# A change to a kernel

A Trainium2 kernel in Tile. Each change is traced through the code before it is run; then its result is given, and at the end why.

## The inputs

The reference program's inputs, by name, type and shape:

~~~text
x: float32 [64, 64, 256]
cond_1024: float32 [64, 256]
L0_cond_conv_b: float32 [256]
L0_cond_Wp: float32 [256, 128]
L0_cond_bp: float32 [128]
L0_cond_Ws: float32 [256, 64]
L0_cond_bs: float32 [64]
L0_cond_A_log: float32 [64]
L0_cond_dt_log: float32 [64]
L0_cond_Wo: float32 [64, 256]
L0_cond_bo: float32 [256]
L0_attn_query_proj: float32 [16, 16, 256]
L0_attn_key_proj: float32 [16, 16, 256]
L0_attn_value_proj: float32 [16, 64, 256]
L0_attn_output_proj: float32 [256, 16, 64]
L0_cond2_weight: float32 [256, 256]
L0_ffn_norm1_w: float32 [256]
L0_ffn_w1: float32 [1024, 256]
L0_ffn_act_scale: float32 [1]
L0_ffn_act_bias: float32 [1]
L0_ffn_norm2_w: float32 [1024]
L0_ffn_w2: float32 [256, 1024]
L1_cond_Wx: float32 [256, 256]
L1_cond_Wh: float32 [256, 256]
L1_cond_b: float32 [256]
L1_attn_W_in: float32 [256, 1024]
L1_attn_W_conv: float32 [512, 1, 4]
L1_attn_b_conv: float32 [512]
L1_attn_W_xproj: float32 [512, 48]
L1_attn_W_dt: float32 [16, 512]
L1_attn_b_dt: float32 [512]
L1_attn_A_log: float32 [512, 16]
L1_attn_D: float32 [512]
L1_attn_W_out: float32 [512, 256]
L1_cond2_W_router: float32 [8, 512]
L1_cond2_router_bias: float32 [8]
L1_cond2_s_w1: float32 [2, 512, 256]
L1_cond2_s_w3: float32 [2, 512, 256]
L1_cond2_s_w2: float32 [2, 256, 512]
L1_cond2_r_w1: float32 [8, 256, 256]
L1_cond2_r_w2: float32 [8, 256, 256]
L1_ffn_Wg: float32 [8, 256]
L1_ffn_W1: float32 [8, 704, 256]
L1_ffn_W2: float32 [8, 704, 256]
L1_ffn_W3: float32 [8, 256, 704]
~~~

## The kernel

This version passes the check below. Parts that the changes do not touch are left out, as marked.

~~~python
import math
from collections import deque
from contextlib import ExitStack, contextmanager
from itertools import chain, cycle, islice, repeat
from types import SimpleNamespace
import concourse.bass as bass
import concourse.tile as tile
from concourse import mybir
from concourse.bass import ts
from concourse.masks import make_identity
from concourse._compat import with_exitstack
F32 = mybir.dt.float32
# ... lines 13 to 16 left out
AX = mybir.AxisListType
PSUM = bass.MemoryType.PSUM
P = 128
B, L, D = 64, 64, 256
NT = B * L
CH = 512
NCH = NT // CH
KD = D // P
CB = CH // L
# ... lines 26 to 28 left out
def setup(ctx, tc, a):
    nc = tc.nc
    g = SimpleNamespace(nc=nc, tc=tc, a=a)
    const = ctx.enter_context(tc.tile_pool(name="const", bufs=1))
    g.ident = const.tile([P, P], F32, name="ident")
    make_identity(nc, g.ident)
    g.identb = const.tile([P, P], BF16, name="identb")
    make_identity(nc, g.identb)
    g.ones = const.tile([P, 1], F32, name="one")
# ... lines 38 to 46 left out
def banks(g):
    stack = ExitStack()
    g.psum, g.tag = stack.enter_context(g.tc.tile_pool(name="psum", bufs=4, space=PSUM)), None
# ... lines 50 to 52 left out
    before = g.psum
    with g.tc.tile_pool(name="pairs", bufs=2, space=PSUM) as g.psum:
# ... lines 55 to 63 left out
    nc.scalar.activation(t1, t1, AF.Exp, scale=-1.0)
# ... lines 65 to 91 left out
    w.col = pool.tile([P, 5], F32, name="col")
    for h in range(2):
        r = slice(h * N, (h + 1) * N)
        for i, src in enumerate((a["bp"][0:N], a["bp"][N : 2 * N], a["bs"], a["A_log"], a["dt_log"])):
            nc.sync.dma_start(w.col[r, i : i + 1], column(src))
    return w
def conditioned_scan(g, keep, loads, between):
# ... lines 99 to 102 left out
    with tc.tile_pool(name="cv", bufs=1) as cvp:
        cv = cvp.tile([P, B, P], F32, name="cv")
        with tc.tile_pool(name="toeplitz", bufs=1) as tp:
# ... lines 106 to 125 left out
        with tc.tile_pool(name="scan", bufs=1) as sp, tc.tile_pool(name="conv", bufs=2) as cp2:
# ... lines 127 to 165 left out
                t2 = cp2.tile([P, CB, L], F32, name="t2")
# ... lines 167 to 171 left out
def attention_loads(g, pool, raw):
# ... lines 173 to 175 left out
    HK, HV = w.H * w.K, w.H * w.V
    w.raw = raw.tile([P, KD, 2 * HK + HV], F32, name="Wraw")
    for src, n0 in ((a["WqT"], 0), (a["WkT"], HK), (a["WvT"], 2 * HK)):
# ... lines 179 to 187 left out
def attention_weights(g, pool, raw, w):
    nc, a = g.nc, g.a
    HK, HV = w.H * w.K, w.H * w.V
# ... lines 191 to 195 left out
    W, Wo, bo = w.raw, w.Wo, w.bo
    ps = bank(g)
# ... lines 198 to 200 left out
    ps = bank(g)
# ... lines 202 to 204 left out
    ps = bank(g, (P, HV // P, L))
# ... lines 206 to 209 left out
    ps = bank(g)
# ... lines 211 to 214 left out
    some = raw.tile([P, KD + 1], F32, name="some")
    nc.vector.tensor_scalar(some[:, :KD], bo, 0.0, None, ALU.not_equal)
    nc.vector.tensor_reduce(some[:, KD:], some[:, :KD], AX.X, ALU.add)
    ps = bank(g)
# ... lines 219 to 236 left out
def value_weights(g, w, v, out, scale=1.0):
    nc = g.nc
    for i in range(0, w.H // 2, 2):
        ps = bank(g, (P, 2, D), tag="acc")
# ... lines 241 to 250 left out
    rows = p_keys.tile([P, NT // CH, 2, P], F32, name="keys")
# ... lines 252 to 256 left out
        ps = bank(g, (P, 2, 2, P), tag="acc")
# ... lines 258 to 261 left out
    (some,) = nc.values_load_multi_w_load_instructions(wa.any, min_val=0, max_val=D)[1]
    with tc.If(some > 0), tc.tile_pool(name="bias", bufs=1) as kp, pairs_of_banks(g):
# ... lines 264 to 267 left out
        made = iter((lambda: value_weights(g, wa, bv, c, 1.0 / L),))
# ... lines 269 to 279 left out
def project(g, wa, cs2, u, v, part):
    nc = g.nc
    UT = CH // 2
    HK = wa.H * wa.K
# ... lines 284 to 286 left out
    ps = [bank(g, (P, 2, UT)) for _ in range(2)]
# ... lines 288 to 304 left out
def attend(g, wa, cs2, units, keys, M, beside, last):
    nc, tc = g.nc, g.tc
    H = wa.H
    HK = H * wa.K
    UT = CH // 2
# ... lines 310 to 313 left out
    with (
        tc.tile_pool(name="at2", bufs=2) as p2,
        tc.tile_pool(name="at3", bufs=3) as p3,
    ):
# ... lines 318 to 371 left out
        for u in range(NU):
            now, nxt = SimpleNamespace(**vars(units[u % 2])), units[(u + 1) % 2]
            now.o = p2.tile([P, H // 2, 2, UT], F32, name="oT")
# ... lines 375 to 387 left out
        for _ in chain.from_iterable(out):
# ... lines 389 to 407 left out
def ternary(g, pool, w, ones, name):
# ... lines 409 to 412 left out
    def pieces():
# ... lines 414 to 429 left out
    w.w1q, w.m1, one = ternary(g, pool, w.w1, ones, "w1")
    w.w2q, w.m2, two = ternary(g, pool, w.w2, ones, "w2")
# ... lines 432 to 441 left out
        ps = bank(g)
# ... lines 443 to 446 left out
def ffn0(g, w):
# ... lines 448 to 454 left out
    with (
        tc.tile_pool(name="f1", bufs=1) as p1,
        tc.tile_pool(name="f2", bufs=2) as p2,
        tc.tile_pool(name="f3", bufs=3) as p3,
    ):
        w1q, m1, w2q, m2, ys, d = w.w1q, w.m1, w.w2q, w.m2, w.ys, w.d
# ... lines 461 to 570 left out
def rnn(g, w, hs):
    nc = g.nc
    xv = g.xT.rearrange("p k (b t) -> p k b t", t=L)
    TB = 4
    order = lambda ins: g.tc.stamp_issue_order_token(ins.ins, "recurrence")
    def ahead(t0, ps):
        for o in range(KD):
            for k in range(KD):
                ins = nc.tensor.matmul(
# ... lines 580 to 584 left out
                    skip_group_check=True,
# ... lines 586 to 589 left out
    now = banks_()
    for _ in ahead(0, now):
        pass
    for t0 in range(0, L, TB):
        after = banks_()
        pieces = ahead(t0 + TB, after) if t0 + TB < L else iter(())
        for t in range(t0, t0 + TB):
            for k in range(KD):
                prev = hs[:, k, :, t - 1] if t else g.condT[:, k, :]
                for o in range(KD):
                    ins = nc.tensor.matmul(
                        now[o][:, t - t0, :],
# ... lines 602 to 605 left out
                        skip_group_check=True,
                    )
                    order(ins)
            for o in range(KD):
# ... lines 610 to 615 stand in the diff
    w.I = a["m_xproj"].shape[0]
    w.S = a["m_A_log"].shape[1]
    w.R = a["m_W_dt"].shape[0]
    w.NI = w.I // P
    w.Win = pool.tile([P, KD, 2 * w.I], F32, name="Win")
    nc.sync.dma_start(w.Win, a["m_W_in"].rearrange("(k p) n -> p k n", p=P))
    w.Wxp = pool.tile([P, w.NI, w.R + 2 * w.S], F32, name="Wxp")
    nc.sync.dma_start(w.Wxp, a["m_xproj"].rearrange("(k p) n -> p k n", p=P))
    w.Wdt = pool.tile([w.R, w.I], F32, name="Wdt")
    nc.sync.dma_start(w.Wdt, a["m_W_dt"])
    w.Wout = pool.tile([P, w.NI, D], F32, name="mWout")
    nc.sync.dma_start(w.Wout, a["m_W_out"].rearrange("(k p) n -> p k n", p=P))
    w.taps = pool.tile([P, w.NI, 4], F32, name="taps")
    nc.sync.dma_start(w.taps, a["m_conv_w"].rearrange("(k p) n -> p k n", p=P))
# ... lines 630 to 637 stand in the diff
    nc, tc = g.nc, g.tc
    NI, S, R = w.NI, w.S, w.R
# ... lines 640 to 686 stand in the diff
                    nc.tensor.matmul(ps, w.Win[:, k, ts(i, P)], hs2[:, k, tok], start=(k == 0), stop=(k == KD - 1))
                    if k == 0:
                        yield MID
                acc = v.xc[:, i, :]
                nc.scalar.activation(acc, ps, AF.Identity, bias=w.col[:, 0, i : i + 1], scale=w.taps[:, i, 3:4])
                for s in range(1, 4):
                    to = seq(acc)[:, :, s:]
                    nc.vector.scalar_tensor_tensor(
                        to, seq(ps)[:, :, : L - s], w.taps[:, i, 3 - s : 4 - s], to, ALU.mult, ALU.add
                    )
                yield
            nc.scalar.activation(v.xc, v.xc, AF.Silu)
            yield
            ps = one()
            for i in range(NI):
                nc.tensor.matmul(ps[:W, :], w.Wxp[:, i, :], v.xc[:, i, :], start=(i == 0), stop=(i == NI - 1))
                if i < NI - 1:
                    yield MID
            nc.scalar.copy(v.dbc, ps[:W, :])
            v.B = tc.dram_tile((S, CH), F32, name=f"B{c}")
            nc.sync.dma_start(v.B, v.dbc[R : R + S, :])
            r = slice(C0, W)
            nc.scalar.copy(v.parts[32 : 32 + S, :], ps[r, :])
            nc.vector.tensor_sub(ps[r, :], ps[r, :], v.parts[32 : 32 + S, :])
            nc.scalar.copy(v.parts[0:S, :], ps[r, :])
# ... lines 712 to 721 stand in the diff
                    nc.scalar.activation(z[:, i, :], ps, AF.Relu, bias=w.col[:, 1, i0 + i : i0 + i + 1])
# ... lines 723 to 738 stand in the diff
            v.sz.append(sz)
            for i in range(PI):
                ps = one()
                for k in range(KD):
                    nc.tensor.matmul(ps, w.Win[:, k, ts(NI + i0 + i, P)], hs2[:, k, ts(c, CH)], start=(k == 0), stop=(k == KD - 1))
                    if k == 0:
                        yield MID
                nc.scalar.copy(sz[:, i, :], ps)
                if i < PI - 1:
# ... lines 748 to 839 stand in the diff
                mid = None
# ... lines 841 to 878 stand in the diff
HR = TR // 2
NHT = NE
EARLY = 8
assert EARLY * TR <= NT - NE * (TR - 1)
def top2_masks(g, pool, sel, rank, n, first_rank):
# ... lines 884 to 887 left out
    rk = rank.unsqueeze(1).to_broadcast([P, n, NE])
    wide = lambda t: t.unsqueeze(2).to_broadcast([P, n, NE])
    for i, to in enumerate((first, second)):
        nc.vector.tensor_reduce(m, sel, AX.X, ALU.max)
        nc.vector.tensor_tensor(to, sel, wide(m), ALU.is_equal)
# ... lines 893 to 915 left out
        rows = NE * chunks * CH
# ... lines 917 to 921 left out
def packed(g):
    nc, tc, a = g.nc, g.tc, g.a
    H = a["moe_r1"].shape[1] // NE
    moe = tc.dram_tile((NE, P, KD * H + H // P * D), F32, name="moe_w")
    HID = a["ffn1_W1"].shape[2]
# ... lines 927 to 929 left out
    ffn1 = tc.dram_tile((NE, P, KD * 2 * HID + (full + 1) * D), F32, name="ffn1_w")
    for e in range(NE):
# ... lines 932 to 942 left out
        src = a["ffn1_W1"][e].rearrange("(k p) n -> p k n", p=P)
        nc.sync.dma_start(w12[:, :, :HID], src)
        src = a["ffn1_W2"][e].rearrange("(k p) n -> p k n", p=P)
# ... lines 946 to 952 left out
class Routing:
    def __init__(self, g, pool, x, name, chunks, lots):
        nc = g.nc
        self.g, self.x, self.name = g, x, name
        self.c0, n = chunks
        self.reg, self.ntl, self.ntt = n * CH, 2 * n * CH // TR, n * TT
        self.sent, self.made = [], []
        self.taken = None
        self.y = g.tc.dram_tile((2 * NT + 2 * TR * (self.ntl + NHT), D), F32, name=f"{name}_y")
        tile = lambda shape, dt, n: pool.tile(shape, dt, name=f"{name}_{n}")
        self.before = tile([P, P], BF16, "before")
        self.ones = tile([P, P], BF16, "onesb")
        nc.gpsimd.memset(self.ones, 1.0)
        nc.gpsimd.affine_select(
            out=self.before, in_=self.ones, compare_op=ALU.is_gt, fill=0.0, base=0, pattern=[[1, P]], channel_multiplier=-1
        )
        self.region = tile([P, NE], F32, "region")
        self.rank = tile([P, NE], F32, "rank")
        for e in range(NE):
            nc.gpsimd.memset(self.region[:, e : e + 1], float(e * self.reg))
            nc.gpsimd.memset(self.rank[:, e : e + 1], float(NE - e))
        self.number = tile([P, self.ntt], F32, "number")
        nc.gpsimd.iota(
            self.number, [[2 * P, self.ntt]], base=0, channel_multiplier=2, allow_small_or_imprecise_dtypes=True
        )
        self.seen = tile([P, NE], F32, "seen")
        nc.gpsimd.memset(self.seen, 0.0)
        self.goes_on = {}
        for n in lots:
            t = self.goes_on[n] = tile([P, NE, n], F32, f"goes_on{n}")
            nc.gpsimd.memset(t, 1.0)
            nc.gpsimd.memset(t[:, :, 0:1], 0.0)
        self.row = tile([P, 2, self.ntt], mybir.dt.int32, "row")
    def choose(self, t0, sel, tags, work):
# ... lines 987 to 995 left out
        upto = work.tile([P, NE, n], F32, name="upto")
        flat = lambda t: t.rearrange("p e t -> p (e t)")
        by = lambda t: t.rearrange("p t e -> p e t")
# ... lines 999 to 1005 left out
        ps = bank(self.g, (P, n, NE))
        nc.tensor.matmul(ps, self.before, both, start=True, stop=False)
        nc.tensor.matmul(ps, self.ones, front, start=False, stop=True)
        at = work.tile([P, n, NE], F32, name="at")
        nc.vector.tensor_tensor(at, ps, wide(self.region), ALU.add)
        rowf = work.tile([P, 2, n], F32, name="rowf")
        for j in range(2):
            to = work.tile([P, n, NE], F32, name="to")
# ... lines 1014 to 1028 left out
    def send(self, c, rows):
        c -= self.c0
        for t in range(TT):
            for j in range(2):
                to = self.row[:, j, c * TT + t : c * TT + t + 1]
                i = self.g.nc.gpsimd.indirect_dma_start(
                    out=self.x, out_offset=bass.IndirectOffsetOnAxis(ap=to, axis=0), in_=rows[:, t, :], in_offset=None
                )
                self.free(i.ins, "in", self.sent)
            yield
    def read(self, out, row, n, sent=None):
# ... lines 1040 to 1042 left out
        self.after(i.ins, sent or self.sent)
    def give(self, to, y):
        i = self.g.nc.gpsimd.indirect_dma_start(
            out=self.y, out_offset=bass.IndirectOffsetOnAxis(ap=to, axis=0), in_=y, in_offset=None
        )
        self.free(i.ins, "out", self.made)
    def fetch(self, c, rows):
        c -= self.c0
        src = self.y[c * 2 * CH : (c + 1) * 2 * CH, :].rearrange("(t p j) d -> p t j d", p=P, j=2)
        i = self.g.nc.sync.dma_start(rows, src)
        self.after(i.ins, self.made)
    def listed(self, work, out, parts):
        nc = self.g.nc
# ... lines 1056 to 1062 stand in the diff
            nc.gpsimd.iota(e, [[0, n], [1, NE]], base=0, channel_multiplier=0, allow_small_or_imprecise_dtypes=True)
            nc.vector.tensor_tensor(inside, i, tall(lo), ALU.is_ge)
            nc.vector.tensor_tensor(t, i, tall(hi), ALU.is_lt)
            nc.vector.tensor_mul(inside, inside, t)
            nc.vector.tensor_mul(e, e, inside)
            nc.vector.tensor_tensor(i, i, tall(lo), ALU.subtract)
            nc.vector.tensor_scalar(i, i, float(rows), None, ALU.mult)
            nc.vector.tensor_tensor(i, i, tall(row), ALU.add)
# ... lines 1071 to 1077 stand in the diff
        nc.vector.tensor_scalar(rank, lists[:, 0, :], -1.0, float(NE), ALU.mult, ALU.add)
        nc.vector.tensor_copy(table, lists)
    def tables(self, pool, n, name):
        return (
            pool.tile([P, 2, n], mybir.dt.int32, name=f"{self.name}_{name}"),
            pool.tile([P, n], F32, name=f"{self.name}_{name}_rank"),
        )
    def counts(self, work):
        nc = self.g.nc
        ps = bank(self.g, (P, NE))
        total = work.tile([P, NE], BF16, name="total")
        nc.vector.tensor_copy(total, self.seen)
        nc.tensor.matmul(ps, self.ones, total, start=True, stop=True)
# ... lines 1091 to 1095 left out
    def ends(self, work, count, name):
        nc = self.g.nc
        one = work.tile([P, NE], F32, name=f"one{name}")
# ... lines 1099 to 1103 left out
    def early(self, pool):
# ... lines 1105 to 1107 left out
        with self.g.tc.tile_pool(name=f"{self.name}_table0", bufs=1) as work:
# ... lines 1109 to 1121 left out
    def tiles(self, pool):
        nc = self.g.nc
        ntl = self.ntl - (EARLY if self.taken is not None else 0)
        out = self.tables(pool, ntl + NHT, "tiles")
        with self.g.tc.tile_pool(name=f"{self.name}_table", bufs=1) as work:
            n, first_t = self.counts(work)
            col = lambda name: work.tile([P, NE], F32, name=name)
            nk = self.reg // TR
            unit = work.tile([P, NE, 2, nk], F32, name="unit")
# ... lines 1131 to 1156 left out
def scores(g, work, W, x, bias=None, one=False):
    nc = g.nc
    ps = bank(g)
# ... lines 1160 to 1175 left out
class Experts:
    def __init__(self, g, pools, packed):
        self.g, self.packed = g, packed
        self.p2, self.p3, self.py, self.pw = pools
    def run(self, sections):
# ... lines 1181 to 1196 left out
        def turn(v):
            S = v.S
# ... lines 1199 to 1204 left out
            pick = self.p2.tile([P, TR // P, 2], F32, name="pick")[:, :S]
            nc.vector.tensor_scalar(pick[:, :, 0], v.x[:, :, RANK], v.rank, None, ALU.is_equal)
            nc.vector.tensor_scalar(pick[:, :, 1], v.x[:, :, RANK], v.rank, None, ALU.not_equal)
            v.to = self.py.tile([P, TR // P], mybir.dt.int32, name="to")[:, :S]
            at = self.p2.tile([P, TR // P], F32, name="at")[:, :S]
# ... lines 1210 to 1215 left out
        def down(v):
            y = self.py.tile([P, TR // P, D], F32, name="gy")
            po = [bank(g, (P, D), tag="acc") for _ in range(v.S)]
            parts = [self.parts(v, s) for s in range(v.S)]
# ... lines 1220 to 1234 left out
        tiles = order()
        ahead = deque()
# ... lines 1237 to 1240 left out
        for _ in range(self.AHEAD):
# ... lines 1242 to 1244 left out
        while ahead:
            yield TILE
            now = ahead.popleft()
# ... lines 1248 to 1254 left out
def in_order(tc, ap, engines, most):
    ins, values = tc.nc.values_load_multi_w_load_instructions(
# ... lines 1257 to 1265 left out
class Gelu(Experts):
    AHEAD = 4
    def weights(self, v, w):
# ... lines 1269 to 1274 left out
        ps = bank(self.g, (P, n, TR))[:, :, : v.rows]
# ... lines 1276 to 1281 left out
    def parts(self, v, s):
        return [(v.h[:, j, ts(s, P)], v.w2[:, j, :]) for j in range(self.H // P)]
class Swiglu(Experts):
    AHEAD = 2
    def weights(self, v, w):
        HID = self.g.a["ffn1_W1"].shape[2]
# ... lines 1288 to 1291 left out
    def up(self, v):
# ... lines 1293 to 1295 left out
        for i in range(full + 1):
# ... lines 1297 to 1306 left out
            else:
# ... lines 1308 to 1312 left out
                for j in range(v.S):
                    nc.vector.tensor_mul(v.h[ts(j, H2), i, ts(j, P)], s[H2:, ts(j, P)], ps[H2:, 0, ts(j, P)])
            yield
    def parts(self, v, s):
        got = [(v.h[:, i, ts(s, P)], v.w3[:, i, :]) for i in range(self.full)]
        r = ts(s, P // 2)
        return got + [(v.h[r, self.full, ts(s, P)], v.w3[r, self.full, :])]
# ... lines 1320 to 1329 stand in the diff
        self.rb = pool.tile([P, NE], F32, name="rbias")
        nc.sync.dma_start(self.rb, a["moe_rb"].partition_broadcast(P))
        for n in ("s1", "s3", "s2"):
            src = a[f"moe_{n}"]
            t = shared.tile([P, src.shape[0] // P, src.shape[1]], F32, name=f"moe_{n}")
            nc.sync.dma_start(t, src.rearrange("(k p) n -> p k n", p=P))
            setattr(self, n, t)
        ps = bank(g)
        for k in range(KD):
            nc.tensor.matmul(ps[:NE, :B], self.Wr[:, KD + k, :], g.condT[:, k, :], start=(k == 0), stop=(k == KD - 1))
        self.cond = pool.tile([NE, B], F32, name="rcond")
        nc.vector.tensor_copy(self.cond, ps[:NE, :B])
# ... lines 1342 to 1360 stand in the diff
        t0 = i * n
        s = work.tile([P, n, NE], F32, name="score")
        nc.scalar.activation(s, self.score[:, t0 : t0 + n, :], AF.Sigmoid)
        sel = work.tile([P, n, NE], F32, name="gsel")
        nc.vector.tensor_tensor(sel, s, self.rb.unsqueeze(1).to_broadcast([P, n, NE]), ALU.add)
        tags = self.tags[:, t0 : t0 + n, :]
        masks = yield from self.routings[i].choose(t0, sel, tags, work)
        yield
        two = work.tile([P, n, 2], F32, name="two")
        for j in range(2):
            mine = work.tile([P, n, NE], F32, name="mine")
            nc.vector.tensor_mul(mine, s, masks[j])
            nc.vector.tensor_reduce(two[:, :, j], mine, AX.X, ALU.add)
        den = work.tile([P, n], F32, name="den")
        big = work.tile([P, n], F32, name="big")
        nc.vector.tensor_add(den, two[:, :, 0], two[:, :, 1])
        nc.gpsimd.tensor_scalar(big, den, 1e-9, 0.25, ALU.is_gt, ALU.mult)
        nc.gpsimd.tensor_scalar(den, den, 1e-9, None, ALU.add)
        nc.vector.reciprocal(den, den)
        nc.vector.tensor_mul(den, den, big)
        nc.gpsimd.tensor_scalar(big, big, -0.5, 0.125, ALU.mult, ALU.add)
        wide = lambda t: t.unsqueeze(2).to_broadcast([P, n, 2])
# ... lines 1383 to 1394 stand in the diff
            ps = bank(g, (P, 2, D))
            for t in range(2):
                for k in range(KD):
                    nc.tensor.transpose(ps[:, t, ts(k, P)], x[:, k, ts(half * 2 + t, P)], g.ident)
# ... lines 1399 to 1406 stand in the diff
            xu = x[:, :, ts(u, UT)]
            h = work.tile([P, NS, UT], F32, name="sh")
            for w in (self.s1, self.s3):
                for i in range(NS):
                    if i % 2 == 0:
                        ps = bank(g, (P, 2, UT))
                    for k in range(KD):
                        nc.tensor.matmul(ps[:, i % 2, :], w[:, k, ts(i, P)], xu[:, k, :], start=(k == 0), stop=(k == KD - 1))
                    if i % 2:
                        to = h[:, i - 1 : i + 1, :]
                        if w is self.s1:
                            nc.scalar.copy(to, ps)
                        else:
                            up = work.tile([P, 2, UT], F32, name="up")
                            nc.scalar.copy(up, ps)
                            nc.gpsimd.tensor_mul(to, to, up)
                    yield
                if w is self.s1:
                    nc.scalar.activation(h, h, AF.Silu)
                    yield
            ps = bank(g, (P, 2, D))
            for t in range(2):
                for i in range(NS):
                    nc.tensor.matmul(ps[:, t, :], h[:, i, ts(t, P)], self.s2[:, i, :], start=(i == 0), stop=(i == NS - 1))
                    if i % 2 and (t, i) != (1, NS - 1):
                        yield
            rows = work.tile([P, 2, D], F32, name="up")
            nc.scalar.mul(rows, ps, 0.125)
# ... lines 1435 to 1447 stand in the diff
        self.routings[c // MLOT].fetch(c, got)
        return got
    def combine(self, rows, got):
        for j in range(2):
            self.g.nc.vector.tensor_add(rows, rows, got[:, :, j, :])
class Gate:
    def __init__(self, g, pool, x):
        nc = g.nc
        self.g = g
        self.Wg = pool.tile([P, KD, NE], F32, name="Wg")
        nc.sync.dma_start(self.Wg, g.a["ffn1_WgT"].rearrange("(k p) n -> p k n", p=P))
        self.routing = Routing(g, pool, x, "ffn1", (0, NCH), [self.LOT * TT])
        self.score = pool.tile([P, NTT, NE], F32, name="gscore")
        self.rows = {}
        self.sends = deque()
# ... lines 1463 to 1474 left out
        self.rows[c] = rows
# ... lines 1476 to 1478 left out
    def lot(self, i, work):
# ... lines 1480 to 1483 left out
        nc.scalar.copy(sel, s)
        tags = work.tile([P, n, RW - D], F32, name="gtags")
        masks = yield from self.routing.choose(i * n, sel, tags, work)
        for j in range(2):
            mine = work.tile([P, n, NE], F32, name="mine")
            nc.vector.tensor_mul(mine, s, masks[j])
            nc.vector.tensor_reduce(tags[:, :, WT - D + j], mine, AX.X, ALU.add)
        yield
        for c in range(i * self.LOT, (i + 1) * self.LOT):
# ... lines 1493 to 1499 stand in the diff
        at = 0
        for mark in tiles:
            n -= mark is TILE
            if n == 0:
                break
            at += 1
            for pieces, many in beside:
                some(pieces, int(at * many) - int((at - 1) * many))
    with ExitStack() as ctx:
        pool = lambda name, bufs: ctx.enter_context(tc.tile_pool(name=name, bufs=bufs))
        p1 = pool("e1", 1)
        gate = Gate(g, p1, x)
        first, q2, q3, qy = pool("qw", Gelu.AHEAD + 1), pool("q2", 2), pool("q3", 2), pool("qy", 6)
        moe0, moe1 = mix.routings
        n = moe0.ntl
        tables1 = []
        tiles = Gelu(g, (q2, q3, qy, first), weights[0]).run(
            [(moe0, lambda: mix.tables, n, NHT, None), (moe1, lambda: tables1[0], n, NHT, None)]
# ... lines 1518 to 1524 stand in the diff
        tiles_on(tiles, n - Gelu.AHEAD + 1, (others, 0.6), (shared, 0.8))
        some(others, None)
        some(shared, None)
        tables1.append(moe1.tiles(p1))
        close()
        pw, p2, p3, py = pool("gw", Swiglu.AHEAD + 1), pool("g2", 2), pool("g3", 3), pool("gy", 4)
        pg, close_pg = scoped(tc, "gate", side="right")
        pg2, close_pg2 = scoped(tc, "gate2", side="right", bufs=2)
        def gates(chunks):
            got = {}
            def fetch(c):
                rows = pg.tile([P, TT, RW], F32, name=f"x2_{c % MLOT}")
                got[c] = rows, mix.fetch(c, rows[:, :, :D], pg2)
            fetch(chunks[0])
            for _ in range(4):
                yield
            for c in chunks:
                if c + 1 in chunks:
                    fetch(c + 1)
                    yield
                rows, routed = got.pop(c)
                mix.combine(rows[:, :, :D], routed)
                yield from gate.chunk(c, rows, pg, pg2)
# ... lines 1548 to 1557 left out
        others = gates(range(MLOT))
# ... lines 1559 to 1565 left out
        others = gates(range(MLOT, NCH))
# ... lines 1567 to 1581 left out
        for c in range(NCH):
# ... lines 1583 to 1585 left out
            for k in range(KD):
                po = bank(g, tag="acc")
                for t in range(TT):
                    for j in range(2):
                        nc.tensor.matmul(
# ... lines 1591 to 1595 left out
                            is_transpose=True,
                            skip_group_check=True,
# ... lines 1598 to 1604 left out
    return stack.enter_context(tc.tile_pool(name=name, bufs=bufs, **kw)), stack.close
@with_exitstack
def tile_adaln_attn_ffn_d2(ctx: ExitStack, tc: tile.TileContext, a: dict, out: bass.AP):
# ... lines 1608 to 1628 left out
    rows = regions(g, p_fill)
    weights = packed(g)
# ... lines 1631 to 1636 left out
    p_mix, close_mix = scoped(tc, "w_mix", side="right")
    p_shared, close_shared = scoped(tc, "w_shared", side="right")
    p_mamba, close_mamba = scoped(tc, "w_mamba", side="right")
    w_mamba = mamba_weights(g, p_mamba)
    p_hs, close_hs = scoped(tc, "hs", side="right")
    hs = p_hs.tile([P, KD, B, L], F32, name="hs")
# ... lines 1643 to 1657 stand in the diff
def layout(np, i):
    def T(v):
        return np.swapaxes(v, -1, -2)
    x, cond = i["x"], i["cond_1024"]
    pad = np.zeros((L - 1, D), cond.dtype)
# ... lines 1663 to 1721 left out
~~~

## The check

Each version is built for the chip and then run in the instruction-level simulator with its race detector on. The run must end, and the outputs must be finite and agree with the reference within bounds. A version can fail by a data race, a semaphore race, a deadlock, NaN or inf, wrong values, a read of memory that it has not written, or a refusal by the build. The simulator fills memory that was never written with NaN and refuses most reads of bytes that still belong to an earlier tile. Tile gives a tile its slot at its first write; tiles of one tag take their slots in the order in which the code first writes them, while other ready work may be reordered; a deadlock over slots is found when the kernel is built. The race detector takes semaphore waits and drains, with what follows from them, as order. Queue order serves between TensorE's matmuls and transposes, except in the row-tile case below; on another engine it does not order a compute instruction's write after an earlier compute instruction's read, whatever the distance. It also counts as data races, when nothing orders them, two engines on one PSUM bank and 32-partition quadrant, reads included; two matmuls from different row tiles of one tiling mode into one bank and quadrant; and two Pool instructions in which different Q7 cores both read or both write the same 16 partitions, the cores being counted from each operand's start partition. A wait on an engine's compute instruction covers its earlier compute instructions. Most reads of SBUF or PSUM bytes last written under another tensor's name are refused, padding included.

## Change 1, to the kernel above

~~~diff
--- before.py
+++ after.py
@@ -610,6 +610,8 @@
                 nc.scalar.activation(hs[:, o, :, t], now[o][:, t - t0, :], AF.Tanh, bias=w.b[:, o : o + 1])
             next(pieces, None)
         now = after
+QN = 4
+QC = P // QN
 def mamba_weights(g, pool):
     nc, a = g.nc, g.a
     w = SimpleNamespace()
@@ -630,8 +632,6 @@
     w.col = pool.tile([P, 3, w.NI], F32, name="mcol")
     for i, n in enumerate(("m_conv_b", "m_b_dt", "m_D")):
         nc.sync.dma_start(w.col[:, i, :], a[n].rearrange("(k p) -> p k", p=P))
-    w.A = pool.tile([P, w.NI, w.S], F32, name="A")
-    nc.sync.dma_start(w.A, a["m_A_log"].rearrange("(k p) n -> p k n", p=P))
     return w
 MID, END = "mid", "end"
 def mamba(g, w, hs, beside):
@@ -640,47 +640,63 @@
     W = R + 2 * S
     C0 = R + S
     assert C0 % 32 == 0 and S <= 32
-    NB = 2
     PI = 2
-    STEPS = NI // PI * S
-    LEFT = 40
+    NG = P // QC
+    NM = S // QN
+    STEPS = NI * NM
+    LEFT = 42
     BESIDE = 56
     BESIDE_LAST = 72
-    nc.scalar.activation(w.A, w.A, AF.Exp)
-    nc.vector.tensor_scalar(w.A, w.A, -1.0, None, ALU.mult)
     hs2 = hs.rearrange("p k b t -> p k (b t)")
     seq = lambda t: t.rearrange("p (b l) -> p b l", l=L)
     with (
         tc.tile_pool(name="m1", bufs=1) as p1,
         tc.tile_pool(name="m2", bufs=2) as p2,
         tc.tile_pool(name="m3", bufs=3) as p3,
-        tc.tile_pool(name="m5", bufs=5) as p5,
         tc.tile_pool(name="mps", bufs=1, space=PSUM) as pp,
     ):
-        tags = cycle(("mp", "yp0", "yp1", "cb"))
+        ng = w.I // QC
+        every = p3.tile([P, ng, S], F32, name="hb")
+        src = g.a["m_A_log"]
+        nc.sync.dma_start(
+            every.rearrange("(n c) g s -> n c g s", c=QC),
+            bass.AP(src.tensor, src.offset, [[0, QN], [S, QC], [QC * S, ng], [1, S]]),
+        )
+        A = p1.tile([P, ng, NM], F32, name="A")
+        for n in range(QN):
+            r = ts(n, QC)
+            nc.vector.tensor_copy(A[r], every[r].rearrange("p g (m n) -> p g n m", n=QN)[:, :, n, :])
+        nc.scalar.activation(A, A, AF.Exp)
+        nc.vector.tensor_scalar(A, A, -1.0, None, ALU.mult)
+        tags = cycle(("mp", "yp", "cb"))
         one = lambda: pp.tile([P, CH], F32, tag=next(tags), name="mp")
         g.psum, g.tag = pp, "mq"
-        dAs = [pp.tile([P, CB, L], F32, name=f"dA{i}") for i in range(3)]
+        dAs = [pp.tile([P, NG // 2, CB, L], F32, name=f"dA{i}") for i in range(2)]
         for t in dAs:
-            nc.vector.memset(t[:, :, 0:1], 0.0)
+            nc.vector.memset(t[:, :, :, 0:1], 0.0)
         rows = 2 * 32 + S
         parts = [p1.tile([rows, CH], BF16, name=f"parts{i}") for i in range(2)]
         for t in parts:
             nc.gpsimd.memset(t, 0.0)
-        unit = p1.tile([P, 2], F32, name="unit")
-        for i in range(2):
-            nc.gpsimd.memset(unit[:, i : i + 1], 1.0 - 2.0 * i)
-        pick = p1.tile([rows, S], BF16, name="pick")
+        unit = p1.tile([P, 1], F32, name="unit")
+        nc.gpsimd.memset(unit, 1.0)
+        pick = p1.tile([rows, NM, QN, QC], BF16, name="pick")
         nc.gpsimd.memset(pick, 0.0)
         for i in range(3):
             r = slice(i * 32, i * 32 + S)
-            nc.vector.tensor_copy(pick[r, :], g.identb[r, r])
+            nc.vector.tensor_copy(
+                pick[r].rearrange("s m n c -> s (m n) c"), g.identb[r, r].unsqueeze(2).to_broadcast([S, S, QC])
+            )
+        total = p1.tile([P, QC], F32, name="total")
+        nc.vector.tensor_reduce(total, g.ident.rearrange("p (n c) -> p c n", c=QC), AX.X, ALU.add)
         def head(c, v):
             tok = ts(c, CH)
             v.xc = p2.tile([P, NI, CH], F32, name="xc")
-            v.delta, v.dx, v.sz = [], [], []
-            v.dbc = p2.tile([W, CH], F32, name="dbc")
+            v.sz = []
+            v.dbc = p1.tile([W, CH], F32, name="dbc")
             v.parts = parts[c % 2]
+            v.delta, v.dx = (tc.dram_tile((NI * P, CH), F32, name=f"{n}{c}") for n in ("delta", "dx"))
+            v.made = 0
             for i in range(NI):
                 ps = one()
                 for k in range(KD):
@@ -712,10 +728,7 @@
             nc.vector.tensor_sub(v.parts[64 : 64 + S, :], ps[r, :], v.parts[0:S, :])
             yield
             for i0 in range(0, NI, PI):
-                z, u = (p3.tile([P, PI, CH], F32, name=n) for n in ("delta", "dx"))
-                v.delta.append(z)
-                v.dx.append(u)
-                t2 = p1.tile([P, PI, CH], F32, name="t2")
+                z, u, t2 = (p1.tile([P, PI, CH], F32, name=n) for n in ("delta", "dx", "t2"))
                 for i in range(PI):
                     ps = one()
                     nc.tensor.matmul(ps, w.Wdt[:, ts(i0 + i, P)], v.dbc[:R, :], start=True, stop=True)
@@ -723,16 +736,18 @@
                     nc.scalar.activation(u[:, i, :], ps, AF.Abs, bias=w.col[:, 1, i0 + i : i0 + i + 1])
                     yield
                 nc.scalar.activation(u, u, AF.Exp, scale=-1.0)
-                nc.scalar.activation(t2, u, AF.Identity, bias=unit[:, 0:1])
+                nc.scalar.activation(t2, u, AF.Ln, bias=unit)
                 for i in range(PI):
                     ps = one()
-                    nc.scalar.activation(ps, t2[:, i, :], AF.Identity, bias=unit[:, 1:2])
-                    nc.vector.tensor_sub(u[:, i, :], ps, u[:, i, :])
+                    nc.scalar.activation(ps, u[:, i, :], AF.Identity, bias=unit)
+                    nc.vector.scalar_tensor_tensor(u[:, i, :], ps, 1.0, u[:, i, :], ALU.subtract, ALU.subtract)
                     yield
-                nc.scalar.activation(t2, t2, AF.Ln)
                 nc.gpsimd.tensor_add(z, z, t2)
                 nc.gpsimd.tensor_sub(z, z, u)
                 nc.gpsimd.tensor_mul(u, z, v.xc[:, i0 : i0 + PI, :])
+                for to, t in ((v.delta, z), (v.dx, u)):
+                    nc.sync.dma_start(to[i0 * P : (i0 + PI) * P, :].rearrange("(i p) t -> p i t", p=P), t)
+                v.made += PI
                 yield
         def gates(c, v, i0):
             sz = p2.tile([P, PI, CH], F32, name="sz")
@@ -748,92 +763,129 @@
                     yield
             nc.scalar.activation(sz, sz, AF.Silu)
             yield
-        def spread_b(v, n):
-            t = p2.tile([P, NB, CH], F32, name="Bn")
-            nc.sync.dma_start(t, v.B[n : n + NB, :].partition_broadcast(P))
+        def spread_b(v, m):
+            t = p1.tile([P, CH], F32, name=f"B{m}")
+            src = v.B[m * QN : (m + 1) * QN, :]
+            nc.sync.dma_start(
+                t.rearrange("(n c) t -> n c t", c=QC), src.unsqueeze(1).to_broadcast([QN, QC, CH])
+            )
             return t
-        def spread_c(v, n):
+        def spread_c(v, m):
             t = pp.tile([P, CH], F32, name="cb")
-            nc.tensor.matmul(t, pick[:, n : n + 1].to_broadcast([rows, P]), v.parts, start=True, stop=True)
+            nc.tensor.matmul(t, pick[:, m].rearrange("s n c -> s (n c)"), v.parts, start=True, stop=True)
             return t
-        def finish(c, v, i0, yT):
-            for i in range(PI):
-                ps = one()
-                for t in range(CH // P):
-                    nc.tensor.transpose(ps[:, ts(t, P)], yT[i][:, t, :], g.ident)
-                y = v.xc[:, i0 + i, :]
-                nc.vector.scalar_tensor_tensor(y, y, w.col[:, 2, i0 + i : i0 + i + 1], ps, ALU.mult, ALU.add)
-                nc.gpsimd.tensor_mul(y, y, v.sz[i0 // PI][:, i, :])
+        def spread(b):
+            c, q = divmod(b, NI)
+            v = vs[c]
+            assert v.made > q
+            if q == 0:
+                v.Bs = [spread_b(v, m) for m in range(NM)]
+            got = SimpleNamespace()
+            for n, src in (("delta", v.delta), ("dx", v.dx)):
+                t = p2.tile([P, NG, CH], F32, name=f"{n}4")
+                src = src[q * P : (q + 1) * P, :].rearrange("(g c) t -> c g t", c=QC)
+                nc.sync.dma_start(
+                    t.rearrange("(n c) g t -> n c g t", c=QC), src.unsqueeze(0).to_broadcast([QN, QC, NG, CH])
+                )
+                setattr(got, n, t)
+            blocks[b] = got
+        def finish(c, v, q, yp):
+            y = v.xc[:, q, :]
+            nc.vector.scalar_tensor_tensor(y, y, w.col[:, 2, q : q + 1], yp, ALU.mult, ALU.add)
+        def gated(c, v):
+            for p in range(NI // PI):
+                y = v.xc[:, p * PI : (p + 1) * PI, :]
+                nc.gpsimd.tensor_mul(y, y, v.sz[p])
                 yield
         def project(c, v):
             nonlocal others
-            x = p2.tile([P, KD, CH], F32, name="x")
+            x = hs2[:, :, ts(c, CH)]
             nc.sync.dma_start(x, g.x[:, :, ts(c, CH)])
-            to = x if c + 1 < NCH else hs2[:, :, :CH]
-            yield
+            yield from gated(c, v)
             for k in range(KD):
                 ps = one()
                 for i in range(NI):
                     nc.tensor.matmul(ps, w.Wout[:, i, ts(k, P)], v.xc[:, i, :], start=(i == 0), stop=(i == NI - 1))
                     if i % 2 and i < NI - 1:
                         yield MID
-                nc.vector.tensor_add(to[:, k, :], x[:, k, :], ps)
+                nc.vector.tensor_add(x[:, k, :], x[:, k, :], ps)
                 yield
-            nc.sync.dma_start(g.x[:, :, ts(c, CH)], to)
+            nc.sync.dma_start(g.x[:, :, ts(c, CH)], x)
             if c + 1 < NCH:
                 for _ in others:
                     pass
-                others = beside(c, x)
+                others = beside(c)
         vs = [SimpleNamespace() for _ in range(NCH)]
-        hbs, decays = {}, {}
-        Bn = None
+        blocks, hbs, cbs = {}, {}, {}
+        def where(s):
+            c, j = divmod(s, STEPS)
+            return c, *divmod(j, NM)
         def inputs(s):
-            nonlocal Bn
-            c, j = divmod(s, STEPS)
-            p, n = divmod(j, S)
-            if n % NB == 0:
-                Bn = spread_b(vs[c], n)
-            hb = hbs[s] = p5.tile([P, PI, CH], F32, name="hb")
-            nc.gpsimd.tensor_mul(hb, vs[c].dx[p], Bn[:, n % NB, :].unsqueeze(1).to_broadcast([P, PI, CH]))
-        def decay(s):
-            c, j = divmod(s, STEPS)
-            p, n = divmod(j, S)
-            decays[s] = [dAs[(s * PI + i) % len(dAs)] for i in range(PI)]
-            for i in range(PI):
+            c, q, m = where(s)
+            hb = hbs[s] = p3.tile([P, NG, CH], F32, name="hb")
+            for p in range(NG // 2):
+                two = slice(p * 2, p * 2 + 2)
+                nc.gpsimd.tensor_mul(
+                    hb[:, two, :], blocks[s // NM].dx[:, two, :], vs[c].Bs[m].unsqueeze(1).to_broadcast([P, 2, CH])
+                )
+        def decay(s, p):
+            c, q, m = where(s)
+            for i in range(2):
+                gr = p * 2 + i
                 nc.scalar.activation(
-                    decays[s][i][:, :, 1:],
-                    seq(vs[c].delta[p][:, i, :])[:, :, 1:],
+                    dAs[p][:, i, :, 1:],
+                    seq(blocks[s // NM].delta[:, gr, :])[:, :, 1:],
                     AF.Exp,
-                    scale=w.A[:, p * PI + i, n : n + 1],
+                    scale=A[:, q * NG + gr, m : m + 1],
                 )
         for _ in head(0, vs[0]):
             pass
         tags = repeat("mp")
         AHEAD = 2
         LAST = NCH * STEPS
+        spread(0)
         for s in range(AHEAD):
             inputs(s)
-        decay(0)
+        for p in range(2):
+            decay(0, p)
         cb = spread_c(vs[0], 0)
         urgent, pieces, others = iter(()), iter(()), iter(())
         mid = None
+        state = lambda ins: tc.stamp_issue_order_token(ins.ins, "state")
+        def some(upto):
+            nonlocal left, mid
+            while left < upto:
+                left += 1
+                got = next(pieces, None) if mid else next(urgent, END)
+                if got is END:
+                    got = next(pieces, None)
+                mid = got
         for s in range(LAST):
-            c, j = divmod(s, STEPS)
-            p, n = divmod(j, S)
+            c, q, m = where(s)
+            j = s % STEPS
             now = vs[c]
             if j == 0:
                 ahead = head(c + 1, vs[c + 1]) if c + 1 < NCH else iter(())
-                pieces = chain(pieces, gates(c, now, 0), islice(ahead, 2 * NI + 1), gates(c, now, PI), ahead)
+                pieces = chain(pieces, ahead, gates(c, now, 0), gates(c, now, PI))
                 left = 0
-            if n == 0:
-                yp = [pp.tile([P, CH // P, P], F32, name=f"yp{i}") for i in range(PI)]
-            hb, dA = hbs.pop(s), decays.pop(s)
-            for i in range(PI):
-                h = hb[:, i, :]
-                ins = nc.vector.tensor_tensor_scan(h, dA[i].rearrange("p b l -> p (b l)"), h, 0.0, ALU.mult, ALU.add)
-                tc.stamp_issue_order_token(ins.ins, "state")
-            ins = nc.vector.tensor_tensor(hb, hb, cb.unsqueeze(1).to_broadcast([P, PI, CH]), ALU.mult)
-            tc.stamp_issue_order_token(ins.ins, "state")
+            if m == 0:
+                yp = pp.tile([P, CH], F32, name="yp")
+                b = s // NM + 1
+                if b < NCH * NI:
+                    v = vs[b // NI]
+                    while getattr(v, "made", 0) <= b % NI:
+                        some(left + 1)
+                    spread(b)
+            hb = hbs.pop(s)
+            flat = lambda t: t.rearrange("p g t -> p (g t)")
+            for p in range(2):
+                h = flat(hb[:, p * 2 : p * 2 + 2, :])
+                state(nc.vector.tensor_tensor_scan(h, dAs[p].rearrange("p i b l -> p (i b l)"), h, 0.0, ALU.mult, ALU.add))
+                if s + 1 < LAST and (s + 1) // NM in blocks:
+                    decay(s + 1, p)
+                if p == 0:
+                    some((2 * j + 1) * LEFT // (2 * (STEPS - 1)))
+            state(nc.vector.tensor_tensor(hb, hb, cb.unsqueeze(1).to_broadcast([P, NG, CH]), ALU.mult))
             if j + AHEAD == STEPS:
                 for _ in chain(urgent, pieces):
                     pass
@@ -841,38 +893,20 @@
             if s + AHEAD < LAST:
                 inputs(s + AHEAD)
             if s + 1 < LAST:
-                decay(s + 1)
-                cb = spread_c(vs[(s + 1) // STEPS], (s + 1) % S)
-            for i in range(PI):
-                for t in range(CH // P):
-                    nc.tensor.matmul(
-                        yp[i][:, t, :],
-                        hb[:, i, ts(t, P)],
-                        g.ident,
-                        start=(n == 0 and t == 0),
-                        stop=(n == S - 1 and t == CH // P - 1),
-                        is_transpose=True,
-                        skip_group_check=True,
-                    )
-            if n == S - 1:
-                yT = [p1.tile([P, CH // P, P], F32, name=f"yT{i}") for i in range(PI)]
-                for i in range(PI):
-                    nc.scalar.copy(yT[i], yp[i])
-                urgent = chain(urgent, finish(c, now, p * PI, yT))
+                cn, _, mn = where(s + 1)
+                cb = spread_c(vs[cn], mn)
+            for i in range(NG):
+                nc.tensor.matmul(yp[ts(i, QC), :], total, hb[:, i, :], start=(m == 0), stop=(m == NM - 1))
+            if m == NM - 1:
+                finish(c, now, q, yp)
                 if j == STEPS - 1:
                     urgent = chain(urgent, project(c, now))
-            while left < (j + 1) * LEFT // (STEPS - AHEAD):
-                left += 1
-                got = next(pieces, None) if mid else next(urgent, END)
-                if got is END:
-                    got = next(pieces, None)
-                mid = got
+            some((2 * j + 2) * LEFT // (2 * (STEPS - 1)))
             most = BESIDE if c + 1 < NCH else BESIDE_LAST
             for _ in range((j + 1) * most // STEPS - j * most // STEPS):
                 next(others, None)
         for _ in chain(urgent, others):
             pass
-    return hs2[:, :, :CH]
 NE = 8
 TT = CH // P
 TR = 256
@@ -1056,7 +1090,7 @@
         table, rank = out
         lists = work.tile([P, *table.shape[1:]], F32, name="tilesf")
         for at, n, rows, lo, hi, row in parts:
-            big = lambda name: work.tile([P, n, NE], F32, name=f"{name}{n}")
+            big = lambda name: work.tile([P, n, NE], F32, name=name)
             tall = lambda t: t.unsqueeze(1).to_broadcast([P, n, NE])
             i, e, inside, t = big("i"), big("e"), big("inside"), big("t")
             nc.gpsimd.iota(i, [[1, n], [0, NE]], base=0, channel_multiplier=0, allow_small_or_imprecise_dtypes=True)
@@ -1071,7 +1105,7 @@
             nc.vector.tensor_mul(i, i, inside)
             nc.vector.tensor_reduce(lists[:, 0, at : at + n], e, AX.X, ALU.add)
             nc.vector.tensor_reduce(lists[:, 1, at : at + n], i, AX.X, ALU.add)
-            spare = work.tile([P, n], F32, name=f"spare{n}")
+            spare = work.tile([P, n], F32, name="spare")
             nc.vector.tensor_reduce(spare, inside, AX.X, ALU.add)
             nc.vector.tensor_scalar(spare, spare, -float(NE * self.reg), float(NE * self.reg), ALU.mult, ALU.add)
             nc.vector.tensor_add(lists[:, 1, at : at + n], lists[:, 1, at : at + n], spare)
@@ -1320,10 +1354,11 @@
 MLOT = NCH // 2
 class Mixture:
     SENDS = {4: (0,), 5: (1,), 6: (2, 3)}
-    def __init__(self, g, pool, shared, x):
+    def __init__(self, g, pool, shared, x, kept):
         nc, a = g.nc, g.a
         self.g = g
         self.pool = pool
+        self.x = kept
         self.routings = [Routing(g, pool, x[n], n, (i * MLOT, MLOT), [TT * MLOT]) for i, n in enumerate(("moe0", "moe1"))]
         self.Wr = pool.tile([P, 2 * KD, NE], F32, name="Wr")
         nc.sync.dma_start(self.Wr, a["moe_WrT"].rearrange("(k p) n -> p k n", p=P))
@@ -1342,19 +1377,20 @@
         self.score = pool.tile([P, NTT, NE], F32, name="rscore")
         self.tags = pool.tile([P, NTT, RW - D], F32, name="rtags")
         self.made = g.tc.dram_tile((NT, D), F32, name="shared_rows")
-    def beside(self, c, x, work):
+    def beside(self, c, work):
         g = self.g
+        x = self.x[:, :, ts(c, CH)]
         pt = yield from scores(g, work, self.Wr[:, :KD, :], x, self.cond[:, ts(c, CB)], one=True)
         g.nc.scalar.copy(self.score[:, ts(c, TT), :], pt)
         yield
         if c == MLOT - 1:
             yield from self.choose(0, work)
         for i in self.SENDS.get(c, ()):
-            yield from self.send(i, work, work)
+            yield from self.send(i, work)
         if c == NCH - 2:
             self.tables = self.routings[0].tiles(self.pool)
             yield
-        yield from self.shared(c, x, work)
+        yield from self.shared(c, work)
     def choose(self, i, work):
         nc = self.g.nc
         n = TT * MLOT
@@ -1383,12 +1419,9 @@
         nc.vector.tensor_tensor(two, two, wide(den), ALU.mult)
         nc.vector.tensor_tensor(tags[:, :, WT - D : WT - D + 2], two, wide(big), ALU.add)
         yield
-    def send(self, c, work, pool, x=None):
+    def send(self, c, pool):
         g, nc = self.g, self.g.nc
-        if x is None:
-            x = work.tile([P, KD, CH], F32, name="xr")
-            nc.sync.dma_start(x, g.x[:, :, ts(c, CH)])
-            yield
+        x = self.x[:, :, ts(c, CH)]
         rows = pool.tile([P, TT, RW], F32, name="rows")
         nc.gpsimd.tensor_copy(rows[:, :, D:], self.tags[:, ts(c, TT), :])
         for half in range(2):
@@ -1399,8 +1432,9 @@
             nc.scalar.copy(rows[:, ts(half, 2), :D], ps)
             yield
         yield from self.routings[c // MLOT].send(c, rows)
-    def shared(self, c, x, work):
+    def shared(self, c, work):
         g, nc = self.g, self.g.nc
+        x = self.x[:, :, ts(c, CH)]
         NS = self.s1.shape[2] // P
         UT = CH // 2
         for u in range(2):
@@ -1435,13 +1469,14 @@
             to = self.made[c * CH + u * UT : c * CH + (u + 1) * UT, :]
             nc.sync.dma_start(to.rearrange("(t p) d -> p t d", p=P), rows)
             yield
-    def rest(self, x, work, pool):
+    def rest(self, work, pool):
+        x = self.x[:, :, (NCH - 1) * CH :]
         pt = yield from scores(self.g, work, self.Wr[:, :KD, :], x, self.cond[:, (NCH - 1) * CB :])
         self.g.nc.scalar.copy(self.score[:, (NCH - 1) * TT :, :], pt)
         yield
         yield from self.choose(1, work)
         for c in range(MLOT, NCH):
-            yield from self.send(c, work, pool, x if c == NCH - 1 else None)
+            yield from self.send(c, pool)
     def fetch(self, c, rows, work):
         self.g.nc.sync.dma_start(rows, self.made[ts(c, CH), :].rearrange("(t p) d -> p t d", p=P))
         got = work.tile([P, TT, 2, D], F32, name="rows2")
@@ -1493,7 +1528,7 @@
             rows = self.rows.pop(c)
             nc.scalar.copy(rows[:, :, D:], tags[:, ts(c % self.LOT, TT), :])
             self.sends.append(self.routing.send(c, rows))
-def mixtures(g, mix, x, weights, out, last, work, close):
+def mixtures(g, mix, x, weights, out, work, close):
     nc, tc = g.nc, g.tc
     some = lambda pieces, n: deque(islice(pieces, n), 0)
     def tiles_on(tiles, n, *beside):
@@ -1518,7 +1553,7 @@
         )
         n += NHT
         next(tiles)
-        others, shared = mix.rest(last, work, q3), mix.shared(NCH - 1, last, work)
+        others, shared = mix.rest(work, q3), mix.shared(NCH - 1, work)
         for _ in range(5):
             some(others, 1)
             some(shared, 3)
@@ -1643,15 +1678,15 @@
     rnn(g, w_rnn, hs)
     close_mid()
     close_x()
-    mix = Mixture(g, p_mix, p_shared, rows)
+    mix = Mixture(g, p_mix, p_shared, rows, hs.rearrange("p k b t -> p k (b t)"))
     close_banks()
     work, close_work = scoped(tc, "beside", side="right")
-    last = mamba(g, w_mamba, hs, lambda c, x: mix.beside(c, x, work))
+    mamba(g, w_mamba, hs, lambda c: mix.beside(c, work))
     close_banks = banks(g)
     def close():
         for one in (close_work, close_hs, close_mamba, close_shared):
             one()
-    mixtures(g, mix, rows["ffn1"], weights, out, last, work, close)
+    mixtures(g, mix, rows["ffn1"], weights, out, work, close)
     close_banks()
     close_mix()
     close_fill()
~~~

### Trace

1. The diff in order.
- Constants: `QN = 4`, `QC = 32`.
- `mamba_weights`: `w.A` and its DMA go.
- `mamba` setup: new `every` (tag `hb`), `A`, `dAs` as two tiles [P,2,8,64], `unit` [P,1], `pick` [rows,NM,4,32], `total` [P,32]. The tag cycle drops to mp/yp/cb.
- `head`: `dbc`, `z`, `u`, `t2` move to bufs=1. `delta` and `dx` go through DRAM tiles, counted by `v.made`.
- `spread_b`, `spread_c`, `spread`, `finish`, `gated`, `project`: new partition layout. `x` becomes a slice of `hs2`.
- Main loop: `where`, `decay(s, p)`, `some`. The order of `pieces` becomes head, gates, gates. The transposes become matmuls with `total`.
- `listed`: tags lose their `{n}` suffix.
- `Mixture` and `mixtures`: read `self.x` (the `hs` tile) instead of `xr` and `last`.

2. Sizes. The two calls `gates(c, now, 0)` and `gates(c, now, PI)` with PI=2 cover NI=4. `g.identb[r, r]` at r=64..64+S and `assert C0 % 32 == 0 and S <= 32` leave S free; the kernel needs S divisible by 4. Taking S=16, NG=4, NM=4 and STEPS=16. PSUM: each dA is 1024 fp32, 4 KiB, two banks; two of them make 4 banks. Adding mp, yp, cb and mq gives 8 banks, which is all of them.

3. Is the layout arithmetic right? Partition n*32+c of `delta4` holds channel g*32+c of block q. `A` at the same partition holds `every[..., m*4+n]` for channel (q*4+g)*32+c. `pick[s, m, n, c]` is 1 where s = 4m+n, so `cb` carries C row 4m+n. `total[p, c]` sums identity columns n*32+c, so it is 1 where p mod 32 = c. The matmul therefore sums the four n into `yp[ts(i, 32)]`, each output in its own quadrant at 0/32/64/96, with `start` at m==0. The numbers agree.

4. Are the scan operands legal? `dAs[p]` is one PSUM input over two banks, and `h` is in SBUF; the Trainium skill (Advanced Engine Details and Errata) says one instruction may read several PSUM banks. Elements at l=0 stay zero from the memset, so sequences do not leak. `finish` reads only one PSUM input, `yp`.

5. Softplus: Ln of u+1 by the activation's bias, then (ps-1)-u. That is the old expression. `unit` is written by memset before use.

6. Does the destination `t.rearrange("(n c) g t -> n c g t", c=QC)` mis-address? The two leading dims are 32 rows by 4 and 1 row by 32, which together are one dim of 128 rows. The skill's DMA page warns about later dims that step partitions. Whether the builder joins these two is not printed; this stays an open risk.

7. Are B tiles overwritten early? `spread(b)` for the next chunk runs at j=12 and its `B2`, `B3` tiles wait for `inputs` of steps 14 and 15, issued later in code at j=12 and 13. Those inputs need `dx4` of the current block, already loaded, and an `hb` slot that older steps release. They need nothing from the new B tiles, so the wait resolves.

8. `delta4` with bufs=2: block b+1 is loaded at m=0 of block b. The last readers of block b-1 are `decay` and `inputs` for step 4b-1, issued by s=4b-2. Closed.

9. `hs2` reuse: `head(c)` and `gates(c)` have read chunk c by the drain at j=14, and `project(c)` first runs after j=15. `close_hs` runs after `some(others, None)` and `some(shared, None)`. Closed.

10. Now the order of `pieces` against `urgent`. `some` does `got = next(pieces, None) if mid else next(urgent, END)`, then `mid = got`. A MID that comes from `urgent` therefore sends the next turn to `pieces`. Trips at the start of chunk c=1, where `urgent` holds `project(0)` and `pieces` starts with `head(2)`:
- turns 1 and 2: `gated` for p=0 and p=1;
- turn 3: `project` k=0 takes mp tile A, matmuls i=0,1, MID;
- turn 4: `head(2)` takes mp tile B, matmul k=0, MID;
- turn 5: `head(2)` matmul k=1, then `activation(acc, ps, ...)` and three `scalar_tensor_tensor` into `v.xc` of chunk 2;
- turn 6: `project` k=0 finishes A with i=2,3 and the add;
- turn 7: `project` k=1 takes mp tile C and reads `xc` of chunk 0.

11. Slots there: `xc` comes from `p2`, bufs=2. Chunk 0 and chunk 1 hold both, and chunk 1 is still being used. The third `xc`, first written in turn 5, needs chunk 0's slot, which is released only after `project(0)` k=1 has read it. That k=1 matmul writes C, of tag mp with one buffer (`pp` bufs=1, `tags = repeat("mp")`), so it needs B released. B is released only after the turn-5 activation and vector ops that read it, and these write the third `xc`.

12. Can reordering break this cycle? Tile A completes, since turn 6 is ready independently. B is first written before C in the code, and tiles of one tag keep that order, so C cannot overtake. No other slot of either tag exists. The cycle xc(2) → release of xc(0) → C → release of B → write of xc(2) stays closed.

13. Why was the former order free of it? Two MIDs in `project`, one per k, let through two turns of `pieces` each, four in all. The old `pieces` began with `gates(c, now, 0)`, exactly four turns: MID, plain, MID, plain. They write `sz`, whose previous readers, the `finish` pieces, came before `project`. `head` started only after `project` was through. The new order puts `head` into those turns.

14. The remaining places. `listed` with shared tags: the printed uses end within each part; `lo`, `hi` and `row` come from left-out lines. `mix.send` reads chunks 0 to 3 in turns 4 to 6, after they are projected, and `rest` reads after the last projection.

15. Weighing: the destination split in step 6 is only possible trouble. The slot cycle of steps 10 to 12 is met on every schedule at chunk 1, and such a deadlock is found while the kernel is built, before any value is computed. The forecast is a deadlock.

Verdict before the run: it deadlocks (chance of passing: 6 in 100).

### Result

The version deadlocked.

~~~text
DeadlockException: Deadlock detected!
Tile i_11454 (needed by I-11458, InstIota from kernel.py::1096) is waiting for a slot of tag 'i' (without tag= or offset=, a tile's tag is its name) of pool 'moe0_table' (bufs=1); all of that tag's slots are held by i_11434.
Tile e_11455 (needed by I-11459, InstIota from kernel.py::1097) is waiting for a slot of tag 'e' (without tag= or offset=, a tile's tag is its name) of pool 'moe0_table' (bufs=1); all of that tag's slots are held by e_11435.
Tile mp_7583 (needed by I-7584, InstMatmult from kernel.py::808) is waiting for a slot of tag 'mp' (without tag= or offset=, a tile's tag is its name) of pool 'mps' (bufs=1); all of that tag's slots are held by mp_7557.
Tile xc_7553 (needed by I-7560, InstActivation from kernel.py::707) is waiting for a slot of tag 'xc' (without tag= or offset=, a tile's tag is its name) of pool 'm2' (bufs=2); all of that tag's slots are held by xc_7005, xc_7130.
If the tiles on a line above must be live at the same time, raise bufs= for their tag or give some of them another tag.
  line 1753, in kernel: with tile.TileContext(nc) as tc:
~~~

## Trying a fix

Step 12's cycle: `mp_7583` (`project`, line 808) waits for `mp_7557`; `xc_7553` (`head`, line 707) waits for `xc_7005`, `xc_7130`. The `i_11454` and `e_11455` lines are likely downstream, stalled through routing. Repair: let four `gates` turns fill `project`'s MID gaps.

~~~diff
--- before.py
+++ after.py
@@ -867,5 +867,5 @@
             if j == 0:
                 ahead = head(c + 1, vs[c + 1]) if c + 1 < NCH else iter(())
-                pieces = chain(pieces, ahead, gates(c, now, 0), gates(c, now, PI))
+                pieces = chain(pieces, gates(c, now, 0), ahead, gates(c, now, PI))
                 left = 0
             if m == 0:
~~~

The two MIDs of `project` admit four turns, all of `gates(c, now, 0)`, so `head` writes the third `xc` only after `project` has issued its reads. The old `sz` is read earlier, by `gated`. `head` starts four turns of `pieces` later, but the `v.made` loop pulls it forward. No space is added. A fault that the build never reached, such as the split DMA destination, remains the main risk. Chance of passing: 82 in 100.

The patched version was refused by the build.

~~~text
ValueError: Unable to balance aps with more than 3 dims for APs hb_6979 and in_m_A_log_dram with shapes [4, 512, 1, 16] and [4, 32, 16, 16]; aps [[8192, 4], [16, 512], [1, 1], [1, 16]] and [[0, 4], [16, 32], [512, 16], [1, 16]]
  Generated at kernel.py:661
  line 1753, in kernel: with tile.TileContext(nc) as tc:
~~~

### A second try, on top of the first

The run shows the first cause was right: the deadlock is gone and a build refusal it hid now shows. The message names `every` (tag `hb`), loaded from `m_A_log` in one DMA. The source has steps 0, 16, 512 and 1 over counts 4, 32, 16 and 16. No two neighbours join, so four dims remain where the builder balances three. The change set this off by folding the QN copies into the pattern. The `delta4` and `dx4` loads in `spread` repeat it: steps 0, 512, 16384, 1. A repair must issue one DMA per 32-partition copy, leaving three dims each. `spread_b` has only three, but its destination's second dim steps partitions, which the Trainium skill (DMA: Bandwidth & Descriptors) says mis-addresses, so it is split likewise.

~~~diff
--- before.py
+++ after.py
@@ -659,11 +659,8 @@
         every = p3.tile([P, ng, S], F32, name="hb")
         src = g.a["m_A_log"]
-        nc.sync.dma_start(
-            every.rearrange("(n c) g s -> n c g s", c=QC),
-            bass.AP(src.tensor, src.offset, [[0, QN], [S, QC], [QC * S, ng], [1, S]]),
-        )
         A = p1.tile([P, ng, NM], F32, name="A")
         for n in range(QN):
             r = ts(n, QC)
+            nc.sync.dma_start(every[r], src.rearrange("(g c) s -> c g s", c=QC))
             nc.vector.tensor_copy(A[r], every[r].rearrange("p g (m n) -> p g n m", n=QN)[:, :, n, :])
         nc.scalar.activation(A, A, AF.Exp)
@@ -766,8 +763,7 @@
         def spread_b(v, m):
             t = p1.tile([P, CH], F32, name=f"B{m}")
-            src = v.B[m * QN : (m + 1) * QN, :]
-            nc.sync.dma_start(
-                t.rearrange("(n c) t -> n c t", c=QC), src.unsqueeze(1).to_broadcast([QN, QC, CH])
-            )
+            for n in range(QN):
+                src = v.B[m * QN + n : m * QN + n + 1, :]
+                nc.sync.dma_start(t[ts(n, QC)], src.to_broadcast([QC, CH]))
             return t
         def spread_c(v, m):
@@ -785,7 +781,6 @@
                 t = p2.tile([P, NG, CH], F32, name=f"{n}4")
                 src = src[q * P : (q + 1) * P, :].rearrange("(g c) t -> c g t", c=QC)
-                nc.sync.dma_start(
-                    t.rearrange("(n c) g t -> n c g t", c=QC), src.unsqueeze(0).to_broadcast([QN, QC, NG, CH])
-                )
+                for k in range(QN):
+                    nc.sync.dma_start(t[ts(k, QC)], src)
                 setattr(got, n, t)
             blocks[b] = got
~~~

Each split load has at most three dims, its destination is a plain 32-partition slice, and the four slices fill all 128 partitions with the values of the old layout. Each block now issues 8 loads instead of 2 and each chunk 16 B loads instead of 4, with no added space. Tile waits for every partial write. The new risks are the size-one broadcast in `spread_b` and a wrong value or race that the build errors hid. Chance of passing: 77 in 100.

The patched version passed the check.

The pass confirms both causes and bears out the reading of the `i` and `e` lines, whose tags stay shared. The patch cures both faults, though it was not run on a chip. It gives up starting `head` first, and `QN` loads replace each single one. The first try was wrong that the `v.made` loop pulls `head` forward. When j=12 of chunk 1 begins, 33 turns have run: 5 of `project`, 5 of `gates` and 23 of `head`, whose 18th already sets `v.made` to 2, so the loop has nothing to do. The second try's "must" is too strong: one load per group would also leave three dims, though its destination would still step partitions in its second dim. The `spread_b` split, which answers no message, was not tested alone. A third `xc` buffer, at a cost in space, was not tried.

## Why change 1 failed

An SBUF or PSUM tile can get its first write only when its tag has a free slot, and tiles of one tag keep the code order of their first writes; both rules come from the statement of the check. Before the change, `gates` filled the gaps in `project` with turns that write no `xc`. The second fault's rule comes from its message: a DMA's patterns must balance within three dims. The removed load of `w.A` had only three.

On a chip. The build stops while the instructions are being ordered, so no program exists and nothing reaches a chip.

The trace in hindsight. The forecast was right, by the true cause; steps 10 to 12 decided it. Step 10 misplaces one turn: "turns 1 and 2: `gated` for p=0 and p=1". The last call of chunk 0 raises the bound from 31*42//30 = 43 to 32*42//30 = 44, so `gated` p=0 falls there and only p=1 in chunk 1; the cycle is unchanged. By the same count `project(c)` begins in the last call of j=15, not after j=15 as step 9 has it; that call still follows the drain at j=14, so step 9's conclusion stands. Step 1 lists `t2` among the tiles that move to bufs=1, but `t2` was already in `p1`. The sizes that step 2 took, S=16 and NI=4, are borne out by the second message. Step 6 looked at the right kind of load but asked only whether the destination's dims join; the source's four dims brought the refusal, first at `every`. Step 14 did not foresee the listed `i` and `e` waits.

To carry over. When generators that share the limited slots of a tag are reordered, list what each can start between two pieces of another, and check whether a started part needs a second tag's slot that only the interrupted generator releases. For a DMA, count the dims that cannot join on the source as well as on the destination.
